# A change to a kernel

A Trainium2 kernel in raw Bass. Each change is traced through the code before it is run; then its result is given, and at the end why.

## The inputs

The reference program's inputs, by name, type and shape:

~~~text
x: float32 [4, 512, 256]
ctx_1024: float32 [4, 512, 256]
g_xattn: float32 [1]
g_ffn: float32 [1]
L0_xattn_Wq: float32 [256, 256]
L0_xattn_bq: float32 [256]
L0_xattn_Wk: float32 [256, 256]
L0_xattn_bk: float32 [256]
L0_xattn_Wv: float32 [256, 256]
L0_xattn_bv: float32 [256]
L0_xattn_Wo: float32 [256, 256]
L0_xattn_bo: float32 [256]
L0_ffn_w_router: float32 [256, 8]
L0_ffn_fc1_w: float32 [8, 256, 512]
L0_ffn_fc2_w: float32 [8, 256, 256]
L0_ffn_gate_w: float32 [256, 512]
L0_ffn_up_w: float32 [256, 512]
L0_ffn_down_w: float32 [512, 256]
~~~

## The kernel

This version passes the check below. Parts that the changes do not touch are left out, as marked.

~~~python
from contextlib import ExitStack
import concourse.bass as bass
from concourse import mybir
P = 128
ALU = mybir.AluOpType
ACT = mybir.ActivationFunctionType
AX = mybir.AxisListType
F32 = mybir.dt.float32
BF16 = mybir.dt.bfloat16
U32 = mybir.dt.uint32
I32 = mybir.dt.int32
def flamingo_layer(nc, x, ctxT, g_xattn, g_ffn, WqT, bq, WkT, bk, WvT, bv, WoT, bo,
                   w_router, fc1_w, fc2_w, gate_w, up_w, down_w, out):
    B, S, D = x.shape
    H = 16
    DK = D // H
    T = B * S
    NT = T // P
    TB = S // P
    DC = D // P
    E = fc1_w.shape[0]
    I2 = fc1_w.shape[2]
    IE = I2 // 2
    ISH = gate_w.shape[1]
    IC = ISH // P
    G = 4
    NG = H // G
    GROUPS = B * NG
    TERMS = 6
    Q_PART = [0, 1, 2, 0, 1, 0]
    K_PART = [0, 0, 0, 1, 1, 2]
    KS = TERMS * DK
    KM = KS + 2
    VW = 2 * DK
    VS = DK + 1
    VROW = (H - 1) * VS + VW
    SLOTS = (2 * T + E * (P - 1)) // P
    UN = 3
    assert SLOTS % UN == 0
    PASSES = SLOTS // UN
    EPS = 1e-5
    q_scr = nc.dram_tensor("q_parts", (B, 3, D, S), BF16, kind="Internal").ap()
    k_scr = nc.dram_tensor("k_parts", (B, 3, D, S), BF16, kind="Internal").ap()
    CAP = T + P
    SPARE = SLOTS - 2 * T // P
    ROWS = E * CAP + SPARE * P
    slot_x = nc.dram_tensor("slot_x", (ROWS, D), F32, kind="Internal").ap()
    slot_y = nc.dram_tensor("slot_y", (SLOTS * P, D), F32, kind="Internal").ap()
    with ExitStack() as stack:
        def sb(name, shape, dt=F32):
            return stack.enter_context(nc.sbuf_tensor(name, shape, dt))
        def sem(name):
            return stack.enter_context(nc.semaphore(name))
        def sems(name, n):
            return [sem(f"{name}{i}") for i in range(n)]
        ident = sb("ident", [P, P])
        before = sb("before", [P, P])
        less = sb("less", [P, 2, P], BF16)
        ones = sb("ones", [P, P])
        W = {n: sb(f"w_{n}", [P, DC, D]) for n in "qkvo"}
        wr = sb("wr", [P, DC, E])
# ... lines 62 to 66 left out
        bias_sc = sb("bias_sc", [P, 2, DC])
# ... lines 68 to 72 left out
        X = sb("X", [P, NT, D])
        CH = sb("CH", [P, NT, D])
        ZERO = sb("ZERO", [P, D])
# ... lines 76 to 82 left out
        R3 = sb("R3", [P, 8192])
        R4 = sb("R4", [P, NT * VROW + 1024])
        PS = stack.enter_context(nc.psum_tensor("PS", [P, 8, 512], F32))
        fc1 = R3[:, :].rearrange("p (c e n) -> p c e n", c=DC, e=E)
        XN = R2[:, 0:2048].rearrange("p (s t d) -> p s t d", s=2, t=TB)
        XNT = R2[:, 2048:4096].rearrange("p (s c n) -> p s c n", s=2, c=DC)
        CT = R2[:, 4096:6144].rearrange("p (s c n) -> p s c n", s=2, c=DC)
        QP = R3[:, 5120:8192].bitcast(BF16).rearrange("p (j a n) -> p j a n", j=4, a=3)
        QS = [R1[:, 1024 * g:1024 * (g + 1)].bitcast(BF16).rearrange("p (h n) -> p h n", h=G) for g in range(NG)]
        KST = [R1[:, 4096 + 1024 * g:4096 + 1024 * (g + 1)].bitcast(BF16).rearrange("p (h n) -> p h n", h=G)
               for g in range(NG)]
        PT = R2[:, :].rearrange("p (k h n) -> p k h n", k=TB, h=G)
        VA = R4[:, 0:NT * VROW].rearrange("p (t w) -> p t w", t=NT)
        OT = [R4[:, NT * VROW + 512 * i:NT * VROW + 512 * (i + 1)] for i in range(2)]
# ... lines 97 to 99 left out
        CTT = R4[:, 0:2048].rearrange("p (s c n) -> p s c n", s=2, c=DC)
        H2T = R1[:, 0:4096].rearrange("p (c n) -> p c n", c=DC)
        SG = R2[:, 4096:5120].rearrange("p (s n) -> p s n", s=2)
        HS = R1[:, 4096:8192].rearrange("p (s c n) -> p s c n", s=2, c=IC)
        XG = R4[:, 0:768].rearrange("p (s d) -> p s d", s=UN)
        XGT = R4[:, 768:1536].rearrange("p (s d) -> p s d", s=UN)
        HE = R4[:, 1536:2304].rearrange("p (s d) -> p s d", s=UN)
        HET = R4[:, 2304:3072].rearrange("p (s d) -> p s d", s=UN)
        SE = R2[:, 5120:5888].rearrange("p (s d) -> p s d", s=UN)
        YE = R2[:, 5888:6656].rearrange("p (s d) -> p s d", s=UN)
        NGA = 8
        GA = R3[:, 0:2 * NGA * D].rearrange("p (s k d) -> p s k d", s=NGA, k=2)
        FO = R3[:, 4096:4096 + NGA * D].rearrange("p (s d) -> p s d", s=NGA)
        LG = sb("LG", [P, NT, E])
# ... lines 114 to 120 left out
        OH = sb("OH", [P, NT, 2, E])
        OHS = sb("OHS", [P, NT, E])
        PRE = sb("PRE", [P, NT + 1, E])
        RK = sb("RK", [P, TB, E])
        PM = sb("PM", [P, NT, 2, E])
# ... lines 126 to 141 left out
        w_in = {n: sem(f"w_in_{n}") for n in ("q", "k", "v", "o", "router", "shared", "fc1", "fc2", "bias", "small")}
        x_in = sems("x_in", B)
        ct_in = sems("ct_in", 2)
        const_ready, consts = sem("const_ready"), sem("consts")
        scaled = sem("scaled")
        ln_stats, ln_mv, ln_ve, ln_rstd = sem("ln_stats"), sem("ln_mv"), sem("ln_ve"), sem("ln_rstd")
        xn_ready, xt_done, xnt_ready = sem("xn_ready"), sem("xt_done"), sem("xnt_ready")
        qk_done, v_done = sem("qk_done"), sem("v_done")
        less_ready = sem("less_ready")
        q1_ready, q2_ready, q3_ready = (sem(n) for n in ("q1_ready", "q2_ready", "q3_ready"))
        less1_done, less2_done = sem("less1_done"), sem("less2_done")
        qp_out = sems("qp_out", 4)
        va_ready = sem("va_ready")
        va_ones = sem("va_ones")
        ld_group = sems("ld_group", NG)
        kones = sem("kones")
# ... lines 158 to 179 left out
        def wait(eng, s, n):
            if not isinstance(n, int) or n > 0:
                eng.wait_ge(s, n)
        def over_slots(eng, step):
            for it in range(2):
                for u in range(UN):
                    step(it, u, it == 0, False)
            with eng.Fori(2, PASSES - 1) as it:
                for u in range(UN):
                    step(it, u, False, False)
            for u in range(UN):
                step(PASSES - 1, u, False, True)
        EARLY = 4 * G
        def smax_schedule(i, kt):
            s = 4 * i + 6 + kt
            return s if s < GROUPS * G else None
        OUT_AT = TB + 1
        M2_AT = 2 * TB + 2
        BE = B - 2
        COMBINED = ((0, 1, 2, 2), (2, 2, 2, 0))
        TAIL = TB * GROUPS - 6
        USERS = [("ctx_t", 0, 0), ("ctx_t", 0, 1), ("wo", 0, 0), ("wo", 0, 1), ("ctx_t", 1, 0), ("ctx_t", 1, 1),
# ... lines 202 to 206 left out
        def bank(kind, b, part=0):
            return 3 + USERS.index((kind, b, part)) % 3
        def gu_bank(n, k):
            if n % 2 == 0:
                return k
            return (2, 6)[k] if n < IC else 2 + k
        def qk_bank(b, j):
            return 2 + j if b < B - 1 or j < 2 else j - 2
        def smax_bank(n):
            if n < 6:
                return 7
            return (4, 5, 7)[(n - 6) % 3] if n < EARLY else 3 + n % 3
        def v_bank(t):
            return 0 if t // 2 else 6
        def early_count(b, j):
            if b < 2:
                return 0
            return 1 if b == 2 else 2
        def ctt(b, c):
            return CTT[:, b % 2, c, :]
# ... lines 227 to 236 left out
            def store_parts(b):
                for j in range(4):
                    dst = k_scr if j < 2 else q_scr
                    sp.wait_ge(q3_ready, 4 * b + j + 1)
                    sp.dma_start(dst[b, :, (j % 2) * P:(j % 2 + 1) * P, :].rearrange("a p n -> p a n"), QP[:, j, :, :])\
                      .then_inc(qp_out[j], 16)
            def parts_stored(b):
                for j in range(4):
                    sp.wait_ge(qp_out[j], 16 * (b + 1))
            def load_group(i):
                b, g = divmod(i, NG)
                if i >= NG:
                    sp.wait_ge(st_done, G * TB * (i - NG + 1))
                rows = slice(g * G * DK, (g + 1) * G * DK)
                for t in range(TERMS):
                    sp.dma_start(QS[g][t * DK:(t + 1) * DK, :, :],
                                 q_scr[b, Q_PART[t], rows, :].rearrange("(h d) n -> d h n", h=G)).then_inc(ld_group[g], 16)
                    sp.dma_start(KST[g][t * DK:(t + 1) * DK, :, :],
                                 k_scr[b, K_PART[t], rows, :].rearrange("(h d) n -> d h n", h=G)).then_inc(ld_group[g], 16)
            def load_max(i):
                for part, s in ((0, m1_ready), (1, m2_ready)):
                    sp.wait_ge(s, i + 1)
                    sp.dma_start(QS[i % NG][KS + part:KS + part + 1, :, :].rearrange("p h n -> p (h n)"),
                                 mparts[:, i % 2, part, :]).then_inc(m_in[i % 2], 16)
# ... lines 261 to 294 left out
            def rows_at(register, last):
                return bass.ds(sp.snap(register, min_val=0, max_val=last), P)
# ... lines 297 to 307 left out
            def slot_dmas(it, u, first, last):
                j = it * UN + u
                if not last:
                    sp.reg_load(load_row[u], row[0:1, bass.ds(j + UN, 1)])
                    sp.wait_ge(xg_t, j + 1)
                    sp.dma_start(XG[:, u, :], slot_x[rows_at(load_row[u], ROWS - P), :]).then_inc(xg_in[u], 16)
                if not (first and u < 2):
                    store_result(j - 2, (u - 2) % UN)
            def store_result(j, u):
                sp.wait_ge(y_ready, j + 1)
                sp.dma_start(slot_y[bass.ds(j * P, P), :], YE[:, u, :]).then_inc(y_out[u], 16)
# ... lines 319 to 328 left out
        def _(pool):
            nc.gpsimd.memset(ident[:, :], 0.0).then_inc(const_ready, 1)
            nc.gpsimd.memset(before[:, :], 1.0).then_inc(const_ready, 1)
            nc.gpsimd.memset(ones[:, :], 1.0).then_inc(consts, 1)
            nc.gpsimd.memset(minus_half[:, :], -0.5).then_inc(consts, 1)
            nc.gpsimd.memset(ZERO[:, :], 0.0).then_inc(zero_ready, 1)
            pool.wait_ge(const_ready, 2)
            nc.gpsimd.affine_select(out=ident[:, :], in_=ident[:, :], compare_op=ALU.not_equal, fill=1.0, base=0,
                                    pattern=[[-1, P]], channel_multiplier=1).then_inc(consts, 1)
            nc.gpsimd.affine_select(out=before[:, :], in_=before[:, :], compare_op=ALU.is_gt, fill=0.0, base=0,
                                    pattern=[[1, P]], channel_multiplier=-1).then_inc(consts, 1)
            nc.gpsimd.iota(io8[:, :], [[1, E]], base=0, channel_multiplier=0,
                           allow_small_or_imprecise_dtypes=True).then_inc(consts, 1)
            nc.gpsimd.iota(io16[:, :], [[P, NT]], base=0, channel_multiplier=0,
                           allow_small_or_imprecise_dtypes=True).then_inc(consts, 1)
            nc.gpsimd.iota(io40[:, :], [[1, SLOTS]], base=0, channel_multiplier=0,
                           allow_small_or_imprecise_dtypes=True).then_inc(consts, 1)
            nc.gpsimd.iota(ecap[:, :], [[CAP, E]], base=0, channel_multiplier=0,
                           allow_small_or_imprecise_dtypes=True).then_inc(consts, 1)
            nc.gpsimd.memset(PRE[:, 0, :], 0.0).then_inc(consts, 1)
            nc.gpsimd.memset(VA[:, :, :], 1.0).then_inc(va_ones, 1)
            pool.wait_ge(consts, 3)
            nc.gpsimd.tensor_scalar(less[:, 0, :], ident[:, :], -1.0, None, ALU.mult).then_inc(less_ready, 1)
            nc.gpsimd.tensor_scalar(less[:, 1, :], ident[:, :], -4.0, None, ALU.mult).then_inc(less_ready, 1)
            pool.wait_ge(va_ones, 1)
            for b in range(B):
                pool.wait_ge(ln_ve, b + 1)
                sl = slice(b * TB, (b + 1) * TB)
                nc.gpsimd.tensor_tensor(rstd[:, sl], var_eps[:, sl], minus_half[:, sl], ALU.pow).then_inc(ln_rstd, 1)
            for g in range(NG):
                pool.wait_ge(kones, g) if g else pool.wait_ge(ln_rstd, B)
                nc.gpsimd.memset(KST[g][KS:KM, :, :], 1.0).then_inc(kones, 1)
            pool.wait_ge(kones, NG)
            def rstd_second(b):
                pool.wait_ge(ln_ve, B + b + 1)
                sl = slice(b * TB, (b + 1) * TB)
                nc.gpsimd.tensor_tensor(rstd[:, sl], var_eps[:, sl], minus_half[:, sl], ALU.pow).then_inc(ln_rstd, 1)
            def scatter(b):
                pool.wait_ge(placed, b + 1)
                for t in range(b * TB, (b + 1) * TB):
                    for k in range(2):
                        nc.gpsimd.indirect_dma_start(slot_x, bass.IndirectOffsetOnAxis(ap=pos[:, t, k:k + 1], axis=0),
                                                     CH[:, t, :], None).then_inc(scattered, 16)
            pool.wait_ge(xn_ready, NT)
            pool.wait_ge(tg_bo_ready, 1)
            for t in range(NT):
                nc.gpsimd.tensor_tensor(X[:, t, :], X[:, t, :], tg_bo[:, :], ALU.add).then_inc(x_biased, 1)
            for b in range(B - 1):
                rstd_second(b)
            scatter(0)
            rstd_second(B - 1)
            for b in range(1, B):
                scatter(b)
            pool.wait_ge(pos_y_ready, 1)
            for u in range(UN):
                pool.wait_ge(y_out[u], 16 * (SLOTS // UN))
            for t in range(NT):
                for k in range(2):
                    if t >= NGA:
                        pool.wait_ge(fo_ready, t - NGA + 1)
                    nc.gpsimd.indirect_dma_start(GA[:, t % NGA, k, :], None, slot_y,
                                                 bass.IndirectOffsetOnAxis(ap=pos_y[:, t, k:k + 1], axis=0))\
                        .then_inc(ga_in[2 * (t % NGA) + k], 16)
        @block.scalar
        def _(act):
            act.dma_start(X[:, 0:TB, :], x[0].rearrange("(t p) d -> p t d", p=P)).then_inc(x_in[0], 16)
            for t_, src in ((bias_qk[:, 0, :], bq), (bias_qk[:, 1, :], bk), (bv_row[:, :], bv.partition_broadcast(P))):
                act.dma_start(t_, src).then_inc(w_in["bias"], 16)
            act.dma_start(X[:, TB:2 * TB, :], x[1].rearrange("(t p) d -> p t d", p=P)).then_inc(x_in[1], 16)
            for t_, src in ((gates[:, 0:1], g_xattn), (gates[:, 1:2], g_ffn), (bo_row[:, :], bo)):
                act.dma_start(t_, src.partition_broadcast(P)).then_inc(w_in["small"], 16)
            act.wait_ge(w_in["bias"], 48)
            nc.scalar.activation(bias_sc[:, 0, :], bias_qk[:, 0, :], ACT.Copy, scale=0.25).then_inc(scaled, 1)
            nc.scalar.activation(bias_sc[:, 1, :], bias_qk[:, 1, :], ACT.Copy).then_inc(scaled, 1)
            act.wait_ge(scaled, 2)
            def xnt_copy(b):
                if b >= 2:
                    act.wait_ge(qk_done, 4 * (b - 1))
                for c in range(DC):
                    act.wait_ge(xt_done, 2 * b + c + 1)
                    nc.scalar.copy(XNT[:, b % 2, c, :], PS[:, c, :]).then_inc(xnt_ready, 1)
            def bias_of(j):
                return bias_sc[:, 1 - j // 2, j % 2:j % 2 + 1]
            def scale_of(j):
                return 1.0 if j < 2 else 0.25
            def first_part(b, j):
                act.wait_ge(qk_done, 4 * b + j + 1)
                if b:
                    act.wait_ge(qp_out[j], 16 * b)
                nc.scalar.activation(QP[:, j, 0, :], PS[:, qk_bank(b, j), :], ACT.Identity, bias=bias_of(j),
                                     scale=scale_of(j)).then_inc(q1_ready, 1)
            def second_part(b, j):
                act.wait_ge(less1_done, 4 * b + j + 1)
                nc.scalar.activation(QP[:, j, 1, :], PS[:, qk_bank(b, j), :], ACT.Identity, bias=bias_of(j),
                                     scale=scale_of(j)).then_inc(q2_ready, 1)
            for b in range(B):
                for j in range(4):
                    if j == 1 and b == 0:
# ... lines 427 to 436 left out
                second_part(b, 3)
            act.wait_ge(w_in["small"], 48)
            nc.scalar.activation(tg[:, :], gates[:, :], ACT.Tanh).then_inc(scaled, 1)
            def m_first(i):
                act.wait_ge(mt_done, i + 1)
                if i >= 2:
                    act.wait_ge(m_in[i % 2], 32 * (i // 2))
                nc.scalar.copy(mparts[:, i % 2, 0, :], PS[0:G * TB, 7, 0:P]).then_inc(m1_ready, 1)
            def out_copy(i):
                act.wait_ge(pv_done, TB * (i + 1))
                if i >= 2:
                    act.wait_ge(ot_t, i - 1)
                nc.scalar.copy(OT[i % 2], PS[:, 6, :]).then_inc(ot_ready, 1)
            def ctt_first(b):
                act.wait_ge(ct_t, 2 * b + 1)
                if b >= 2:
                    act.wait_ge(wo_done, 2 * (b - 1))
                nc.scalar.copy(ctt(b, 0), PS[:, bank("ctx_t", b, 0), :]).then_inc(ctt_ready[0], 1)
            def h2t_first(b):
                act.wait_ge(h2_t, 2 * b + 1)
                nc.scalar.copy(H2T[:, 0, b * S:(b + 1) * S], PS[:, bank("h2_t", b, 0), :]).then_inc(h2t_ready[0], 1)
            for i in range(GROUPS):
                if i == 0:
# ... lines 460 to 478 left out
            def silu(b, c):
                n = IC * b + c
                act.wait_ge(gu_done, n + 1)
                if n >= 2:
                    act.wait_ge(hs_ready, n - 1)
                nc.scalar.activation(SG[:, n % 2, :], PS[:, gu_bank(n, 0), :], ACT.Silu).then_inc(silu_ready, 1)
# ... lines 485 to 498 left out
            act.wait_ge(xg_t, 1)
            nc.scalar.copy(XGT[:, 0, :], PS[:, 0, 0:D]).then_inc(xgt_ready, 1)
            def hidden_copy(j, u):
                act.wait_ge(he_t, j + 1)
                nc.scalar.copy(HET[:, u, :], PS[:, 4, 0:IE]).then_inc(het_ready, 1)
            def slot_acts(it, u, first, last):
                j = it * UN + u
                act.wait_ge(h1_done, j + 1)
                wait(act, he_ready, j - UN + 1)
                nc.scalar.activation(SE[:, u, :], PS[:, 1 + u, 0:IE], ACT.Silu).then_inc(se_ready, 1)
                if not (last and u == UN - 1):
                    act.wait_ge(xg_t, j + 2)
                    nc.scalar.copy(XGT[:, (u + 1) % UN, :], PS[:, 0, 0:D]).then_inc(xgt_ready, 1)
                if not (first and u == 0):
                    hidden_copy(j - 1, (u - 1) % UN)
# ... lines 514 to 519 left out
        def _(dve):
            def layernorm(b, n0):
                sl = slice(b * TB, (b + 1) * TB)
                for t in range(TB):
                    nc.vector.bn_stats(stats[:, b * TB + t, :], X[:, b * TB + t, :]).then_inc(ln_stats, 1)
                dve.wait_ge(ln_stats, 4 * (n0 + b + 1))
                for t in range(TB):
                    nc.vector.bn_aggr(mv[:, b * TB + t, :], stats[:, b * TB + t, :]).then_inc(ln_mv, 1)
                dve.wait_ge(ln_mv, 4 * (n0 + b + 1))
                nc.vector.tensor_scalar(var_eps[:, sl], mv[:, sl, 1], EPS, None, ALU.add).then_inc(ln_ve, 1)
            def normalise(b, n0, dst, ready):
                dve.wait_ge(ln_rstd, n0 + b + 1)
                for t in range(TB):
                    tt = b * TB + t
                    nc.vector.tensor_scalar(dst(t), X[:, tt, :], mv[:, tt, 0:1], rstd[:, tt:tt + 1],
                                            ALU.subtract, ALU.mult).then_inc(ready, 1)
            def one_max(n):
                s, qt = divmod(n, TB)
                i, j = divmod(s, G)
                dve.wait_ge(smax_done, n + 1)
                if n % 16 == 0 and i >= 2:
                    dve.wait_ge(mt_done, i - 1)
                nc.vector.tensor_reduce(nmax[:, i % 2, j * TB + qt:j * TB + qt + 1], PS[:, smax_bank(n), :], AX.X,
                                        ALU.max, negate=True).then_inc(max_ready, 1)
            early = iter(range(EARLY))
            def early_max(count):
                for _ in range(count):
                    one_max(next(early))
            def third_part(b, j):
                dve.wait_ge(less2_done, 4 * b + j + 1)
                nc.vector.tensor_scalar(QP[:, j, 2, :], PS[:, qk_bank(b, j), :], 1.0 if j < 2 else 0.25,
                                        bias_sc[:, 1 - j // 2, j % 2:j % 2 + 1], ALU.mult, ALU.add).then_inc(q3_ready, 1)
            dve.wait_ge(x_in[0], 16)
            layernorm(0, 0)
            dve.wait_ge(w_in["bias"], 48)
            dve.wait_ge(scaled, 2)
            dve.wait_ge(va_ones, 1)
            for b in range(B):
                if 0 < b < B - 1:
                    dve.wait_ge(xt_done, 2 * b)
                    normalise(b + 1, 0, lambda t: XN[:, (b + 1) % 2, t, :], xn_ready)
                for t in range(TB):
                    if b and t in (1, 2):
                        third_part(b - 1, t + 1)
                    dve.wait_ge(v_done, 2 * b + t // 2 + 1)
                    nc.vector.tensor_tensor(
                        VA[:, b * TB + t, 0:H * VS].rearrange("p (h w) -> p h w", w=VS)[:, :, 0:DK],
                        PS[:, v_bank(t), (t % 2) * D:(t % 2 + 1) * D].rearrange("p (h w) -> p h w", w=DK),
                        bv_row[:, :].rearrange("p (h w) -> p h w", w=DK), ALU.add).then_inc(va_ready, 1)
                    early_max(b // 3)
                if b == 0:
# ... lines 571 to 576 left out
                    layernorm(b + 2, 0)
                early_max(early_count(b, 0))
                early_max(early_count(b, 1))
                third_part(b, 0)
                early_max(early_count(b, 2))
                third_part(b, 1)
                early_max(early_count(b, 3))
            for j in (2, 3):
                third_part(B - 1, j)
            def head_max(s):
                for qt in range(TB):
                    one_max(TB * s + qt)
            def m_second(i):
                dve.wait_ge(m1_ready, i + 1)
                nc.vector.tensor_tensor(mparts[:, i % 2, 1, :], PS[0:G * TB, 7, 0:P], mparts[:, i % 2, 0, :],
                                        ALU.subtract).then_inc(m2_ready, 1)
            def denominators(i):
                dve.wait_ge(ot_t, i + 1)
                if i >= 2:
                    dve.wait_ge(ctx_ready, i - 1)
                o = PS[:, 7, :].rearrange("p (q h w) -> p q h w", q=TB, h=G)
                nc.vector.reciprocal(rden[:, i % 2, :, :], o[:, :, :, DK]).then_inc(rden_ready, 1)
            def head_out(i):
                b, g = divmod(i, NG)
                dve.wait_ge(rden_ready, i + 1)
                o = PS[:, 7, :].rearrange("p (q h w) -> p q h w", q=TB, h=G)
                nc.vector.tensor_tensor(
                    CH[:, b * TB:(b + 1) * TB, g * G * DK:(g + 1) * G * DK].rearrange("p q (h w) -> p q h w", h=G),
                    o[:, :, :, 0:DK], rden[:, i % 2, :, :].unsqueeze(3).to_broadcast([P, TB, G, DK]),
                    ALU.mult).then_inc(ctx_ready, 1)
            dve.wait_ge(w_in["small"], 48)
            dve.wait_ge(scaled, 3)
            nc.vector.tensor_scalar(tg_bo[:, :], bo_row[:, :], tg[:, 0:1], None, ALU.mult).then_inc(tg_bo_ready, 1)
            def ctt_second(b):
                dve.wait_ge(ct_t, 2 * b + 2)
                if b >= 2:
                    dve.wait_ge(wo_done, 2 * (b - 1))
                nc.vector.tensor_copy(ctt(b, 1), PS[:, bank("ctx_t", b, 1), :]).then_inc(ctt_ready[1], 1)
            def residual(b):
                dve.wait_ge(x_biased, TB * (b + 1))
                for h in range(2):
                    dve.wait_ge(wo_done, 2 * b + h + 1)
                    tt = slice(b * TB + 2 * h, b * TB + 2 * h + 2)
                    nc.vector.scalar_tensor_tensor(out=X[:, tt, :], in0=PS[:, bank("wo", b, h), :].rearrange("p (t d) -> p t d", t=2),
                                                   scalar=tg[:, 0:1], in1=X[:, tt, :], op0=ALU.mult, op1=ALU.add)\
                        .then_inc(x1_ready, 1)
            def statistics(b):
                dve.wait_ge(x1_ready, 2 * b + 2)
                layernorm(b, B)
            def h2t_second(b):
                dve.wait_ge(h2_t, 2 * b + 2)
                dve.wait_ge(st_done, G * TB * (GROUPS - 1 + b // 2))
                nc.vector.tensor_copy(H2T[:, 1, b * S:(b + 1) * S], PS[:, bank("h2_t", b, 1), :]).then_inc(h2t_ready[1], 1)
            def logits(b):
                dve.wait_ge(lg_done, b + 1)
                nc.vector.tensor_copy(LG[:, b * TB:(b + 1) * TB, :],
                                      PS[:, bank("router", b), 0:TB * E].rearrange("p (t e) -> p t e", t=TB)).then_inc(lg_ready, 1)
            def hidden(b, c):
                n = IC * b + c
                dve.wait_ge(silu_ready, n + 1)
                if b >= 2:
                    dve.wait_ge(down_done, 2 * (b - 1))
                nc.vector.tensor_tensor(HS[:, b % 2, c, :], SG[:, n % 2, :], PS[:, gu_bank(n, 1), :], ALU.mult)\
                    .then_inc(hs_ready, 1)
            def shared_out(b, h):
                dve.wait_ge(down_done, 2 * b + h + 1)
                tt = slice(b * TB + 2 * h, b * TB + 2 * h + 2)
                nc.vector.scalar_tensor_tensor(out=X[:, tt, :], in0=PS[:, 6 + h, :].rearrange("p (t d) -> p t d", t=2),
                                               scalar=tg[:, 1:2], in1=X[:, tt, :], op0=ALU.mult, op1=ALU.add)\
                    .then_inc(base_ready, 1)
            chain = [0]
            def step(ins):
                chain[0] += 1
                ins.then_inc(dve_route, 1)
                dve.wait_ge(dve_route, chain[0])
            def many(instructions):
                for ins in instructions:
                    chain[0] += 1
                    ins.then_inc(dve_route, 1)
                dve.wait_ge(dve_route, chain[0])
# ... lines 657 to 673 left out
            def place(b):
                sl = slice(b * TB, (b + 1) * TB)
                dve.wait_ge(ranked, b + 1)
                step(nc.vector.tensor_tensor(RK[:, :, :], PS[:, bank("rank", b), 0:TB * E].rearrange("p (t e) -> p t e", t=TB),
                                             ecap[:, :].unsqueeze(1).to_broadcast([P, TB, E]), ALU.add))
                step(nc.vector.tensor_tensor(PM[:, sl, :, :], OH[:, sl, :, :],
                                             RK[:, :, :].unsqueeze(2).to_broadcast([P, TB, 2, E]), ALU.mult))
                step(nc.vector.tensor_reduce(posf[:, sl, :], PM[:, sl, :, :], AX.X, ALU.add))
                nc.vector.tensor_copy(pos[:, sl, :], posf[:, sl, :]).then_inc(placed, 1)
                dve.wait_ge(placed, b + 1)
# ... lines 684 to 706 left out
            def place_results():
                step(nc.vector.tensor_tensor(shift[:, 0, :], tl[:, 3, :], tl[:, 0, :], ALU.subtract))
                step(nc.vector.scalar_tensor_tensor(out=shift[:, 1, :], in0=shift[:, 0, :], scalar=float(P), in1=ecap[:, :],
                                                    op0=ALU.mult, op1=ALU.subtract))
                step(nc.vector.tensor_tensor(PM[:, :, :, :].rearrange("p t k e -> p (t k) e"), OH[:, :, :, :].rearrange("p t k e -> p (t k) e"),
                                             shift[:, 1, :].unsqueeze(1).to_broadcast([P, 2 * NT, E]), ALU.mult))
                step(nc.vector.tensor_reduce(back[:, :, :], PM[:, :, :, :], AX.X, ALU.add))
                nc.vector.tensor_tensor(pos_y[:, :, :], posf[:, :, :], back[:, :, :], ALU.add).then_inc(pos_y_ready, 1)
# ... lines 715 to 735 left out
            def normalised(b):
                normalise(b, B, lambda t: CH[:, b * TB + t, :], h2_ready)
# ... lines 738 to 797 left out
            def slot_result(it, u):
                dve.wait_ge(y_done, it * UN + u + 1)
                wait(dve, y_out[u], it * 16)
                nc.vector.tensor_copy(YE[:, u, :], PS[:, 5 + u, 0:D]).then_inc(y_ready, 1)
            def slot_products(it, u, first, last):
                j = it * UN + u
                dve.wait_ge(se_ready, j + 1)
                wait(dve, he_t, j - UN + 1)
                nc.vector.tensor_tensor(HE[:, u, :], SE[:, u, :], PS[:, 1 + u, IE:I2], ALU.mult).then_inc(he_ready, 1)
                if u == UN - 1:
                    slot_result(it, 0)
                elif not first:
                    slot_result(it - 1, u + 1)
# ... lines 811 to 813 left out
            def combine(t):
                n = t % NGA
                dve.wait_ge(ga_in[2 * n], 16 * (t // NGA + 1))
                dve.wait_ge(ga_in[2 * n + 1], 16 * (t // NGA + 1))
                dve.wait_ge(base_ready, 2 * (t // TB + 1))
                nc.vector.scalar_tensor_tensor(out=X[:, t, :], in0=GA[:, n, 0, :], scalar=scg[:, 0, t:t + 1],
                                               in1=X[:, t, :], op0=ALU.mult, op1=ALU.add).then_inc(fo1, 1)
                dve.wait_ge(fo1, t + 1)
                if t >= NGA:
                    dve.wait_ge(fo_out[n], 16 * (t // NGA))
                nc.vector.scalar_tensor_tensor(out=FO[:, n, :], in0=GA[:, n, 1, :], scalar=scg[:, 1, t:t + 1],
                                               in1=X[:, t, :], op0=ALU.mult, op1=ALU.add).then_inc(fo_ready, 1)
            done = iter(range(NT))
            for b, tiles_after in zip(range(BE, B), COMBINED):
# ... lines 828 to 839 left out
        def _(pe):
            mm = nc.tensor.matmul
            pe.wait_ge(consts, 3)
            def rows_transpose(b):
                for c in range(DC):
                    pe.wait_ge(xn_ready, TB * (b + 1))
                    if b:
                        pe.wait_ge(xnt_ready, 2 * b)
                    pe.wait_ge(va_ready, TB * max(b, 1))
                    for t in range(TB):
                        last = nc.tensor.transpose(PS[:, c, t * P:(t + 1) * P], XN[:, b % 2, t, c * P:(c + 1) * P], ident[:, :])
                    last.then_inc(xt_done, 1)
            def scores_for_max(n):
                s, qt = divmod(n, TB)
                i, j = divmod(s, G)
                b, g = divmod(i, NG)
                if j == 0 and qt == 0:
                    pe.wait_ge(ld_group[g], 16 * 2 * TERMS * (b + 1))
                if n == 0:
                    pe.wait_ge(va_ready, 2 * TB)
                if 1 <= n < 6:
                    pe.wait_ge(max_ready, n)
                if n in (6, 7):
                    pe.wait_ge(q3_ready, 4 * (B - 1))
                if n == 8:
                    pe.wait_ge(max_ready, 6)
                if 9 <= n < EARLY:
                    pe.wait_ge(max_ready, n - 2)
                if n >= EARLY:
                    pe.wait_ge(max_ready, max(n - 2, EARLY))
                if n == EARLY + 2:
                    pe.wait_ge(q3_ready, 4 * (B - 1) + 2)
                mm(PS[:, smax_bank(n), :], QS[g][0:KS, j, qt * P:(qt + 1) * P], KST[g][0:KS, j, :],
                   start=True, stop=True).then_inc(smax_done, 1)
            early = iter(range(EARLY))
            def early_scores(count):
                for _ in range(count):
                    scores_for_max(next(early))
            def less_first(b, j):
                pe.wait_ge(q1_ready, 4 * b + j + 1)
                mm(PS[:, qk_bank(b, j), :], less[:, j // 2, :], QP[:, j, 0, :], start=False, stop=True, skip_group_check=True).then_inc(less1_done, 1)
            def less_second(b, j):
                pe.wait_ge(q2_ready, 4 * b + j + 1)
                mm(PS[:, qk_bank(b, j), :], less[:, j // 2, :], QP[:, j, 1, :], start=False, stop=True, skip_group_check=True).then_inc(less2_done, 1)
            pe.wait_ge(less_ready, 2)
            for b in range(B):
                s = b % 2
                pe.wait_ge(w_in["v"], 16)
                pe.wait_ge(ct_in[s], 16 * (b // 2 + 1))
                for t in range(TB):
# ... lines 890 to 894 left out
                                  W["v"][:, c, :], start=(c == 0), stop=(c == DC - 1))
                    if t % 2:
                        last.then_inc(v_done, 1)
                    if b and t == 0:
                        less_first(b - 1, 3)
                        less_second(b - 1, 2)
                    if b and t == 1:
                        less_second(b - 1, 3)
                    early_scores(b // 3)
                for j in range(4):
                    if j == 1 and b == 0:
# ... lines 906 to 908 left out
                    if j == 2:
                        pe.wait_ge(xnt_ready, 2 * (b + 1))
                    if b:
                        pe.wait_ge(q3_ready, 4 * (b - 1) + j + 1)
                    if b == B - 1 and j == 2:
                        pe.wait_ge(va_ready, TB * B)
                    pe.wait_ge(w_in["k" if j < 2 else "q"], 16)
                    w, src = (W["k"], CT) if j < 2 else (W["q"], XNT)
                    for c in range(DC):
                        last = mm(PS[:, qk_bank(b, j), :], w[:, c, (j % 2) * P:(j % 2 + 1) * P], src[:, s, c, :],
                                  start=(c == 0), stop=(c == DC - 1))
                    last.then_inc(qk_done, 1)
                    if j:
                        less_first(b, j - 1)
                    if j >= 2:
                        less_second(b, j - 2)
                    early_scores(early_count(b, j))
            less_first(B - 1, 3)
            less_second(B - 1, 2)
            less_second(B - 1, 3)
            def max_transpose(i):
                pe.wait_ge(max_ready, TB * G * (i + 1))
                if i == 0:
                    pe.wait_ge(va_ready, TB * B)
                if i >= 2:
                    pe.wait_ge(ctx_ready, i - 1)
                nc.tensor.transpose(PS[0:G * TB, 7, 0:P], nmax[:, i % 2, :], ident[:, :]).then_inc(mt_done, 1)
            def values(i, kt):
                b, g = divmod(i, NG)
                pe.wait_ge(exp_done, G * (TB * i + kt + 1))
                if kt == 0 and i:
                    pe.wait_ge(ot_ready, i)
                if kt == 0 and i == 0:
                    pe.wait_ge(va_ready, TB * B)
                for j in range(G):
                    last = mm(PS[32 * j:32 * j + VW, 6, :], VA[:, b * TB + kt, (g * G + j) * VS:(g * G + j) * VS + VW], PT[:, kt, j, :],
                              start=(kt == 0), stop=(kt == TB - 1), tile_position=(0, 32 * j))
                last.then_inc(pv_done, 1)
            def out_transpose(i):
                pe.wait_ge(ot_ready, i + 1)
                pe.wait_ge(m2_ready, min(i + 2, GROUPS))
                wait(pe, ctx_ready, i)
                for qt in range(TB):
                    last = nc.tensor.transpose(PS[:, 7, qt * P:(qt + 1) * P], OT[i % 2][:, qt * P:(qt + 1) * P], ident[:, :])
                last.then_inc(ot_t, 1)
# ... lines 954 to 969 left out
            def ctx_transpose(b):
                pe.wait_ge(ctx_ready, NG * (b + 1))
                for c in range(DC):
                    bank_free("ctx_t", b, c)
                    for t in range(TB):
                        last = nc.tensor.transpose(PS[:, bank("ctx_t", b, c), t * P:(t + 1) * P],
                                                   CH[:, b * TB + t, c * P:(c + 1) * P], ident[:, :])
                    last.then_inc(ct_t, 1)
            def out_projection(b):
                pe.wait_ge(w_in["o"], 16)
                for c in range(DC):
                    pe.wait_ge(ctt_ready[c], b + 1)
                for h in range(2):
                    bank_free("wo", b, h)
                    for t in range(2):
                        for c in range(DC):
                            last = mm(PS[:, bank("wo", b, h), t * D:(t + 1) * D],
                                      ctt(b, c)[:, (2 * h + t) * P:(2 * h + t + 1) * P],
                                      W["o"][:, c, :], start=(c == 0), stop=(c == DC - 1))
                    last.then_inc(wo_done, 1)
            def h2_transpose(b):
                pe.wait_ge(h2_ready, TB * (b + 1))
                for c in range(DC):
                    bank_free("h2_t", b, c)
                    for t in range(TB):
                        last = nc.tensor.transpose(PS[:, bank("h2_t", b, c), t * P:(t + 1) * P],
                                                   CH[:, b * TB + t, c * P:(c + 1) * P], ident[:, :])
                    last.then_inc(h2_t, 1)
            def router(b):
                pe.wait_ge(w_in["router"], 16)
                for c in range(DC):
                    pe.wait_ge(h2t_ready[c], b + 1)
                bank_free("router", b)
                for t in range(TB):
                    for c in range(DC):
                        last = mm(PS[:, bank("router", b), t * E:(t + 1) * E], H2T[:, c, b * S + t * P:b * S + (t + 1) * P], wr[:, c, :],
                                  start=(c == 0), stop=(c == DC - 1))
                last.then_inc(lg_done, 1)
            def rank(b):
                sl = slice(b * TB, (b + 1) * TB)
                at = PS[:, bank("rank", b), 0:TB * E]
                pe.wait_ge(chosen, b + 1)
                bank_free("rank", b)
                mm(at, before[:, :], OHS[:, sl, :].rearrange("p t e -> p (t e)"), start=True, stop=False)
                mm(at, ones[:, :], PRE[:, sl, :].rearrange("p t e -> p (t e)"), start=False, stop=True).then_inc(ranked, 1)
            def tail(n):
                if n == 0:
# ... lines 1017 to 1026 left out
                if n == 5:
                    router(0)
                    out_projection(2)
            pe.wait_ge(consts, 9)
            max_transpose(0)
            for n in range(EARLY, 6 * TB):
                scores_for_max(n)
            pe.wait_ge(q3_ready, 4 * B)
            for i in range(GROUPS):
                b, g = divmod(i, NG)
                pe.wait_ge(m_in[i % 2], 32 * (i // 2 + 1))
                if i < NG:
                    pe.wait_ge(kones, g + 1)
                def scores(kt, j):
                    n = G * (TB * i + kt) + j
                    if n >= 3:
                        pe.wait_ge(exp_done, n - 2)
                    mm(PS[:, n % 3, :], KST[g][0:KM, j, kt * P:(kt + 1) * P], QS[g][0:KM, j, :],
                       start=True, stop=True).then_inc(st_done, 1)
                for kt in range(TB):
                    s = smax_schedule(i, kt)
# ... lines 1048 to 1071 left out
            def gate_up(b, c):
                n = IC * b + c
                if n == 0:
                    pe.wait_ge(w_in["shared"], 48)
                    pe.wait_ge(exp_done, G * TB * GROUPS)
                if n == 1:
# ... lines 1078 to 1090 left out
            def down(b):
                pe.wait_ge(hs_ready, IC * (b + 1))
                pe.wait_ge(ctx_ready, GROUPS)
                for t in range(TB):
                    if b:
                        pe.wait_ge(base_ready, 2 * (b - 1) + t // 2 + 1)
                    for c in range(IC):
                        last = mm(PS[:, 6 + t // 2, (t % 2) * D:(t % 2 + 1) * D], HS[:, b % 2, c, t * P:(t + 1) * P],
                                  wdown[:, c, :], start=(c == 0), stop=(c == IC - 1))
                    if t % 2:
                        last.then_inc(down_done, 1)
            def count():
                pe.wait_ge(placed, B)
                bank_free("count", 0)
                mm(PS[:, bank("count", 0), 0:E], ones[:, :], PRE[:, NT, :], start=True, stop=True).then_inc(counted, 1)
# ... lines 1106 to 1133 left out
            def expert_of(register):
                return bass.ds(pe.snap(register, min_val=0, max_val=E - 1), 1)
            def transpose_rows(it, u):
                pe.wait_ge(xg_in[u], (it + 1) * 16)
                wait(pe, xgt_ready, it * UN + u)
                for c in range(DC):
                    last = nc.tensor.transpose(PS[:, 0, c * P:(c + 1) * P], XG[:, u, c * P:(c + 1) * P], ident[:, :])
                last.then_inc(xg_t, 1)
            def transpose_hidden(j, u):
                pe.wait_ge(he_ready, j + 1)
                wait(pe, het_ready, j)
                for c in range(IE // P):
                    last = nc.tensor.transpose(PS[:, 4, c * P:(c + 1) * P], HE[:, u, c * P:(c + 1) * P], ident[:, :])
                last.then_inc(he_t, 1)
            def second_product(j, u):
                e = expert_of(expert2[u])
                pe.wait_ge(het_ready, j + 1)
                wait(pe, y_ready, j - UN + 1)
                for c in range(IE // P):
                    last = mm(PS[:, 5 + u, 0:D], HET[:, u, c * P:(c + 1) * P], fc2[:, c, e, :],
                              start=(c == 0), stop=(c == IE // P - 1))
                last.then_inc(y_done, 1)
# ... lines 1156 to 1193 left out
_INS = ['x', 'ctx_1024T', 'g_xattn', 'g_ffn', 'WqT', 'bq', 'WkT', 'bk', 'WvT', 'bv', 'WoT', 'bo',
        'w_router', 'fc1_w', 'fc2_w', 'gate_w', 'up_w', 'down_w']
def kernel(**inputs):
# ... lines 1197 to 1200 left out
    B, S, D = a['x'].shape
# ... lines 1202 to 1212 left out
    for name, v in zip(_INS, laid):
        v = _np.ascontiguousarray(v)
        arrays[f"in_{name}_dram"] = v
        args.append(nc.dram_tensor(f"in_{name}_dram", v.shape, mybir.dt.from_np(v.dtype), kind="ExternalInput").ap())
    args.append(nc.dram_tensor("out_dram", (B, S, D), F32, kind="ExternalOutput").ap())
# ... lines 1218 to 1221 left out
~~~

## The check

Each version is built for the chip and then run in the instruction-level simulator with its race detector on. The run must end, and the outputs must be finite and agree with the reference within bounds. A version can fail by a data race, a semaphore race, a deadlock, NaN or inf, wrong values, a read of memory that it has not written, or a refusal by the build. The simulator fills memory that was never written with NaN and refuses most reads of bytes that still belong to an earlier tile.

## Change 1, to the kernel above

~~~diff
--- before.py
+++ after.py
@@ -55,7 +55,6 @@
             return [sem(f"{name}{i}") for i in range(n)]
         ident = sb("ident", [P, P])
         before = sb("before", [P, P])
-        less = sb("less", [P, 2, P], BF16)
         ones = sb("ones", [P, P])
         W = {n: sb(f"w_{n}", [P, DC, D]) for n in "qkvo"}
         wr = sb("wr", [P, DC, E])
@@ -87,6 +86,7 @@
         XN = R2[:, 0:2048].rearrange("p (s t d) -> p s t d", s=2, t=TB)
         XNT = R2[:, 2048:4096].rearrange("p (s c n) -> p s c n", s=2, c=DC)
         CT = R2[:, 4096:6144].rearrange("p (s c n) -> p s c n", s=2, c=DC)
+        REST = R3[:, 0:2048].rearrange("p (j n) -> p j n", j=4)
         QP = R3[:, 5120:8192].bitcast(BF16).rearrange("p (j a n) -> p j a n", j=4, a=3)
         QS = [R1[:, 1024 * g:1024 * (g + 1)].bitcast(BF16).rearrange("p (h n) -> p h n", h=G) for g in range(NG)]
         KST = [R1[:, 4096 + 1024 * g:4096 + 1024 * (g + 1)].bitcast(BF16).rearrange("p (h n) -> p h n", h=G)
@@ -147,9 +147,9 @@
         ln_stats, ln_mv, ln_ve, ln_rstd = sem("ln_stats"), sem("ln_mv"), sem("ln_ve"), sem("ln_rstd")
         xn_ready, xt_done, xnt_ready = sem("xn_ready"), sem("xt_done"), sem("xnt_ready")
         qk_done, v_done = sem("qk_done"), sem("v_done")
-        less_ready = sem("less_ready")
+        wq_scaled = sem("wq_scaled")
         q1_ready, q2_ready, q3_ready = (sem(n) for n in ("q1_ready", "q2_ready", "q3_ready"))
-        less1_done, less2_done = sem("less1_done"), sem("less2_done")
+        rest_ready = sem("rest_ready")
         qp_out = sems("qp_out", 4)
         va_ready = sem("va_ready")
         va_ones = sem("va_ones")
@@ -347,18 +347,26 @@
                            allow_small_or_imprecise_dtypes=True).then_inc(consts, 1)
             nc.gpsimd.memset(PRE[:, 0, :], 0.0).then_inc(consts, 1)
             nc.gpsimd.memset(VA[:, :, :], 1.0).then_inc(va_ones, 1)
-            pool.wait_ge(consts, 3)
-            nc.gpsimd.tensor_scalar(less[:, 0, :], ident[:, :], -1.0, None, ALU.mult).then_inc(less_ready, 1)
-            nc.gpsimd.tensor_scalar(less[:, 1, :], ident[:, :], -4.0, None, ALU.mult).then_inc(less_ready, 1)
+            pool.wait_ge(consts, 2)
             pool.wait_ge(va_ones, 1)
-            for b in range(B):
+            def rstd_first(b):
                 pool.wait_ge(ln_ve, b + 1)
                 sl = slice(b * TB, (b + 1) * TB)
                 nc.gpsimd.tensor_tensor(rstd[:, sl], var_eps[:, sl], minus_half[:, sl], ALU.pow).then_inc(ln_rstd, 1)
-            for g in range(NG):
-                pool.wait_ge(kones, g) if g else pool.wait_ge(ln_rstd, B)
-                nc.gpsimd.memset(KST[g][KS:KM, :, :], 1.0).then_inc(kones, 1)
-            pool.wait_ge(kones, NG)
+            def third_part(b, j):
+                pool.wait_ge(q2_ready, 4 * b + j + 1)
+                nc.gpsimd.tensor_tensor(QP[:, j, 2, :], REST[:, j, :], QP[:, j, 1, :], ALU.subtract).then_inc(q3_ready, 1)
+            rstd_first(0)
+            rstd_first(1)
+            for b in range(B):
+                if b + 2 < B:
+                    rstd_first(b + 2)
+                for j in range(4):
+                    third_part(b, j)
+                pool.wait_ge(q3_ready, 4 * (b + 1))
+                nc.gpsimd.memset(KST[b][KS:KM, :, :], 1.0).then_inc(kones, 1)
+                pool.wait_ge(kones, b + 1)
+            assert NG == B
             def rstd_second(b):
                 pool.wait_ge(ln_ve, B + b + 1)
                 sl = slice(b * TB, (b + 1) * TB)
@@ -401,6 +409,9 @@
             nc.scalar.activation(bias_sc[:, 0, :], bias_qk[:, 0, :], ACT.Copy, scale=0.25).then_inc(scaled, 1)
             nc.scalar.activation(bias_sc[:, 1, :], bias_qk[:, 1, :], ACT.Copy).then_inc(scaled, 1)
             act.wait_ge(scaled, 2)
+            act.wait_ge(w_in["q"], 16)
+            for c in range(DC):
+                nc.scalar.activation(W["q"][:, c, :], W["q"][:, c, :], ACT.Copy, scale=0.25).then_inc(wq_scaled, 1)
             def xnt_copy(b):
                 if b >= 2:
                     act.wait_ge(qk_done, 4 * (b - 1))
@@ -409,18 +420,15 @@
                     nc.scalar.copy(XNT[:, b % 2, c, :], PS[:, c, :]).then_inc(xnt_ready, 1)
             def bias_of(j):
                 return bias_sc[:, 1 - j // 2, j % 2:j % 2 + 1]
-            def scale_of(j):
-                return 1.0 if j < 2 else 0.25
             def first_part(b, j):
                 act.wait_ge(qk_done, 4 * b + j + 1)
                 if b:
                     act.wait_ge(qp_out[j], 16 * b)
                 nc.scalar.activation(QP[:, j, 0, :], PS[:, qk_bank(b, j), :], ACT.Identity, bias=bias_of(j),
-                                     scale=scale_of(j)).then_inc(q1_ready, 1)
+                                     scale=1.0).then_inc(q1_ready, 1)
             def second_part(b, j):
-                act.wait_ge(less1_done, 4 * b + j + 1)
-                nc.scalar.activation(QP[:, j, 1, :], PS[:, qk_bank(b, j), :], ACT.Identity, bias=bias_of(j),
-                                     scale=scale_of(j)).then_inc(q2_ready, 1)
+                act.wait_ge(rest_ready, 4 * b + j + 1)
+                nc.scalar.copy(QP[:, j, 1, :], REST[:, j, :]).then_inc(q2_ready, 1)
             for b in range(B):
                 for j in range(4):
                     if j == 1 and b == 0:
@@ -545,10 +553,13 @@
             def early_max(count):
                 for _ in range(count):
                     one_max(next(early))
-            def third_part(b, j):
-                dve.wait_ge(less2_done, 4 * b + j + 1)
-                nc.vector.tensor_scalar(QP[:, j, 2, :], PS[:, qk_bank(b, j), :], 1.0 if j < 2 else 0.25,
-                                        bias_sc[:, 1 - j // 2, j % 2:j % 2 + 1], ALU.mult, ALU.add).then_inc(q3_ready, 1)
+            def rest(b, j):
+                dve.wait_ge(q1_ready, 4 * b + j + 1)
+                if b:
+                    dve.wait_ge(q3_ready, 4 * (b - 1) + j + 1)
+                nc.vector.scalar_tensor_tensor(out=REST[:, j, :], in0=PS[:, qk_bank(b, j), :],
+                                               scalar=bias_sc[:, 1 - j // 2, j % 2:j % 2 + 1], in1=QP[:, j, 0, :],
+                                               op0=ALU.add, op1=ALU.subtract).then_inc(rest_ready, 1)
             dve.wait_ge(x_in[0], 16)
             layernorm(0, 0)
             dve.wait_ge(w_in["bias"], 48)
@@ -560,7 +571,7 @@
                     normalise(b + 1, 0, lambda t: XN[:, (b + 1) % 2, t, :], xn_ready)
                 for t in range(TB):
                     if b and t in (1, 2):
-                        third_part(b - 1, t + 1)
+                        rest(b - 1, t + 1)
                     dve.wait_ge(v_done, 2 * b + t // 2 + 1)
                     nc.vector.tensor_tensor(
                         VA[:, b * TB + t, 0:H * VS].rearrange("p (h w) -> p h w", w=VS)[:, :, 0:DK],
@@ -577,12 +588,12 @@
                     layernorm(b + 2, 0)
                 early_max(early_count(b, 0))
                 early_max(early_count(b, 1))
-                third_part(b, 0)
+                rest(b, 0)
                 early_max(early_count(b, 2))
-                third_part(b, 1)
+                rest(b, 1)
                 early_max(early_count(b, 3))
             for j in (2, 3):
-                third_part(B - 1, j)
+                rest(B - 1, j)
             def head_max(s):
                 for qt in range(TB):
                     one_max(TB * s + qt)
@@ -860,7 +871,7 @@
                 if 1 <= n < 6:
                     pe.wait_ge(max_ready, n)
                 if n in (6, 7):
-                    pe.wait_ge(q3_ready, 4 * (B - 1))
+                    pe.wait_ge(rest_ready, 4 * (B - 1))
                 if n == 8:
                     pe.wait_ge(max_ready, 6)
                 if 9 <= n < EARLY:
@@ -868,20 +879,13 @@
                 if n >= EARLY:
                     pe.wait_ge(max_ready, max(n - 2, EARLY))
                 if n == EARLY + 2:
-                    pe.wait_ge(q3_ready, 4 * (B - 1) + 2)
+                    pe.wait_ge(rest_ready, 4 * (B - 1) + 2)
                 mm(PS[:, smax_bank(n), :], QS[g][0:KS, j, qt * P:(qt + 1) * P], KST[g][0:KS, j, :],
                    start=True, stop=True).then_inc(smax_done, 1)
             early = iter(range(EARLY))
             def early_scores(count):
                 for _ in range(count):
                     scores_for_max(next(early))
-            def less_first(b, j):
-                pe.wait_ge(q1_ready, 4 * b + j + 1)
-                mm(PS[:, qk_bank(b, j), :], less[:, j // 2, :], QP[:, j, 0, :], start=False, stop=True, skip_group_check=True).then_inc(less1_done, 1)
-            def less_second(b, j):
-                pe.wait_ge(q2_ready, 4 * b + j + 1)
-                mm(PS[:, qk_bank(b, j), :], less[:, j // 2, :], QP[:, j, 1, :], start=False, stop=True, skip_group_check=True).then_inc(less2_done, 1)
-            pe.wait_ge(less_ready, 2)
             for b in range(B):
                 s = b % 2
                 pe.wait_ge(w_in["v"], 16)
@@ -895,11 +899,6 @@
                                   W["v"][:, c, :], start=(c == 0), stop=(c == DC - 1))
                     if t % 2:
                         last.then_inc(v_done, 1)
-                    if b and t == 0:
-                        less_first(b - 1, 3)
-                        less_second(b - 1, 2)
-                    if b and t == 1:
-                        less_second(b - 1, 3)
                     early_scores(b // 3)
                 for j in range(4):
                     if j == 1 and b == 0:
@@ -909,23 +908,19 @@
                     if j == 2:
                         pe.wait_ge(xnt_ready, 2 * (b + 1))
                     if b:
-                        pe.wait_ge(q3_ready, 4 * (b - 1) + j + 1)
+                        pe.wait_ge(rest_ready, 4 * (b - 1) + j + 1)
                     if b == B - 1 and j == 2:
                         pe.wait_ge(va_ready, TB * B)
-                    pe.wait_ge(w_in["k" if j < 2 else "q"], 16)
+                    if j < 2:
+                        pe.wait_ge(w_in["k"], 16)
+                    else:
+                        pe.wait_ge(wq_scaled, DC)
                     w, src = (W["k"], CT) if j < 2 else (W["q"], XNT)
                     for c in range(DC):
                         last = mm(PS[:, qk_bank(b, j), :], w[:, c, (j % 2) * P:(j % 2 + 1) * P], src[:, s, c, :],
                                   start=(c == 0), stop=(c == DC - 1))
                     last.then_inc(qk_done, 1)
-                    if j:
-                        less_first(b, j - 1)
-                    if j >= 2:
-                        less_second(b, j - 2)
                     early_scores(early_count(b, j))
-            less_first(B - 1, 3)
-            less_second(B - 1, 2)
-            less_second(B - 1, 3)
             def max_transpose(i):
                 pe.wait_ge(max_ready, TB * G * (i + 1))
                 if i == 0:
@@ -1031,7 +1026,7 @@
             max_transpose(0)
             for n in range(EARLY, 6 * TB):
                 scores_for_max(n)
-            pe.wait_ge(q3_ready, 4 * B)
+            pe.wait_ge(rest_ready, 4 * B)
             for i in range(GROUPS):
                 b, g = divmod(i, NG)
                 pe.wait_ge(m_in[i % 2], 32 * (i // 2 + 1))
~~~

### Trace

1. The hunks, in order.
   - Tensor `less` goes.
   - View `REST` is added: R3[:, 0:2048] fp32, four slices of 512.
   - Semaphores `less_ready`, `less1_done`, `less2_done` go; `wq_scaled`, `rest_ready` come.
   - Pool: the `consts` wait is 2, not 3. `rstd_first` is spread out, `third_part` writes QP part 2 there, and each KST memset follows its batch.
   - Scalar: W["q"] is scaled by 0.25 in place, `first_part` uses scale 1.0, and `second_part` copies REST.
   - Vector: `rest` replaces `third_part` at the same places.
   - PE: the subtracting matmuls go, bank waits move from `q3_ready` to `rest_ready`, and q products wait for `wq_scaled`.

2. Space and views. `less` was [128, 2, 128] bf16, 512 bytes a partition, and it is gone. REST adds no storage. REST covers R3 columns 0..2047 and QP columns 5120..8191, so the two are disjoint. Who else holds columns 0..2047? `fc1` spans all of R3 (2·8·512 = 8192), and GA (0..4095) serves the final combine. The fc1 load lies in the left-out SP lines. QP also lies under fc1, so a load of the whole view must follow the QP stores, and those wait for `q3_ready`, which comes after every REST read. A load of the first half alone at an earlier time cannot be excluded from the printed lines.

3. Arithmetic. For q, the scaled weights give 0.25·x·W in PSUM, and `bias_sc[:, 0]` is already 0.25·bq. j = 0, 1 select bias index 1 (k); j = 2, 3 select index 0 (q). Then q1 = bf16(PSUM + bias), REST = (PSUM + bias) − q1, q2 = bf16(REST), q3 = bf16(REST − q2). The removed matrices −1 and −4 formed the same differences, and a power-of-two scale loses nothing here. The three parts represent the same number.

4. W["q"]. Scalar waits `w_in["q"]` ≥ 16, writes two slices and raises `wq_scaled` to 2 = DC. PE reads it for j ≥ 2 only after `wq_scaled` ≥ 2. Could the new early wait starve Scalar? Its own printed DMAs and bias work precede it. PE's v and k products for b = 0 do not use `wq_scaled`, so a load held behind them would still come. No printed line makes the q load depend on later Scalar work.

5. REST, first trip b = 0, j = 0. `first_part` raises q1_ready to 1. Vector waits for that, reads bank 2 and QP part 0, writes REST[0], and rest_ready is 1. Scalar copies it, q2_ready is 1. Pool waits q2_ready ≥ 1, subtracts, q3_ready is 1. Each reader follows its writer through a semaphore.
   Middle trip b = 2, j = 1: `rest` waits q3_ready ≥ 6, so Pool's read for b = 1 is done, and Scalar's read preceded it through q2. Last trip b = 3, j = 3: the wait is q3_ready ≥ 12.
   All four semaphores count in order 4b + j: Vector emits (b,0), (b,1), then (b,2), (b,3) in the next batch or after the loop.

6. QP reuse. Does Pool overwrite part 2 while the old store reads it? Pool has no `qp_out` wait. `first_part(b, j)` waits qp_out[j] ≥ 16·b, and Pool is downstream of it through q1, rest and q2. SP waits q3_ready ≥ 4b + j + 1, which also covers parts 0 and 1 by the same chain. That ordering holds both ways.

7. PSUM banks. Scalar now reads a q/k bank once and Vector reads it last, ordered by q1_ready; `second_part` reads SBUF only. PE for batch b waits rest_ready ≥ 4(b−1)+j+1 before rewriting the bank.
   Scores n = 6, 7 take banks 4 and 5 after rest_ready ≥ 12, which is rest(2, 3). n = 18 takes bank 3 after rest_ready ≥ 14, which is rest(3, 1). The attention scores take banks 0, 1, 2 after rest_ready ≥ 16, past rest(3, 0), (3, 2) and (3, 3). With n = 16 and 17 on banks 4 and 5, the batch 3 parts in banks 0..3 are untouched.

8. Operand legality. Pool's subtract has REST, QP and QP, all SBUF; the Trainium skill (PSUM) forbids GpSimd any PSUM operand, and this one has none. Vector's `scalar_tensor_tensor` has one PSUM tensor, one SBUF tensor and an SBUF [P,1] scalar, within the limit of one PSUM tensor input. Scalar writes SBUF bf16. The removed `start=False` accumulation leaves every q/k group opening with start at c == 0.

9. Pool's constants. The increments of `consts` run ones, minus_half, ident, so 2 includes minus_half, the only constant `rstd_first` needs. Pool increments this semaphore alone and its queue is FIFO. The explicit wait suits the Trainium skill's GPSIMD page, which asks for a semaphore wait across cores. New neighbours `third_part` and memset touch different bytes: QP and KST rows 96..97.

10. Does Pool's new order make a cycle? Sequence: rstd 0, 1, 2, third(0, 0..3), memset KST[0], rstd 3, third(1, ·), and so on. rstd 2 needs layernorm(2), which Vector issues in b = 0 before rest(0, 0). Vector's normalise(2) in b = 1 needs ln_rstd 3, already ahead of third(0, ·). rstd 3 needs layernorm(3), in Vector's b = 1 before rest(1, 0). Normalise(3) in b = 2 needs ln_rstd 4; Pool reaches it after third(0, 3), whose rest(0, 3) is in Vector's b = 1 at t = 2. No cycle there.

11. Scalar against Vector. Scalar's second_part(b, 3) waits for rest(b, 3), which Vector issues in b + 1 at t = 2 after the v products for t = 0, 1; PE's printed lines for those need no later Scalar work. For b = 3, rest(3, 0) follows maxima 8..11, whose scores PE issues after j = 0 and 1. rest(3, 1) follows maxima 12, 13, issued after j = 2, so xnt_copy(3) must precede second_part(3, 1). The Scalar loop body is left out; if second_part(b, 1) follows first_part(b, 2), as the removed PE order (less_first(b, 1) after the j = 2 product) suits, xnt is already consumed. For n = 6, rest(2, 3) needs only q1 = 12 and q3 = 8, both earlier.

12. KST ones. Pool memsets KST[b] after q3_ready ≥ 4(b+1); kones reaches 4 after q3_ready 16. Attention score i < 4 waits kones ≥ g + 1. The max products read rows 0..95 only, and the group DMAs write rows 0..95, so nothing overlaps the later memset. B = 4 matches NG = 4 in the assert, as GROUPS counts four groups a batch and the loops name `KST[b]`.

13. Weighing. No fault follows from the printed lines. The riskiest new access is Vector's rewrite of REST[j], closed by `dve.wait_ge(q3_ready, 4 * (b - 1) + j + 1)`. The remaining doubts are the unseen fc1 load time over R3[0:2048] and the unseen Scalar loop order. The forecast is a pass.

Verdict before the run: it passes the check (chance of passing: 82 in 100).

### Result

The version passed the check. It also gave the right result on a Trainium2 chip.

## Why change 1 passed

A near version failed with a data race:

~~~text
RaceCondition: Serialization hazard (Pool instruction with Q7 core 6 writing SBUF partitions 96-111 then Pool instruction with Q7 core 0 writing SBUF partitions 96-111): the earlier instruction is Pool instruction #38 and engine Pool is only synchronized with Pool instructions through #34 when the current instruction issues; two Q7 cores both reading, or both writing, the same 16 SBUF partitions at the same time can corrupt data and hang the Pool engine (seen on trn2 hardware). Make the Pool engine wait for the earlier instruction's completion before it issues the current one.
Earlier instruction:
[cut]
~~~

From that version to this one:

~~~diff
--- before.py
+++ after.py
@@ -364,8 +364,8 @@
                 for j in range(4):
                     third_part(b, j)
-            for g in range(NG):
-                pool.wait_ge(kones, g) if g else pool.wait_ge(ln_rstd, B)
-                nc.gpsimd.memset(KST[g][KS:KM, :, :], 1.0).then_inc(kones, 1)
-            pool.wait_ge(kones, NG)
+                pool.wait_ge(q3_ready, 4 * (b + 1))
+                nc.gpsimd.memset(KST[b][KS:KM, :, :], 1.0).then_inc(kones, 1)
+                pool.wait_ge(kones, b + 1)
+            assert NG == B
             def rstd_second(b):
                 pool.wait_ge(ln_ve, B + b + 1)
~~~

The place most easily broken is Pool's mix of `third_part` and the KST memset. The subtract spans 128 partitions from partition 0, so core 6 writes partitions 96–111. The memset of `KST[b][KS:KM, :, :]` starts at partition 96 (KS = 6·16), so its core 0 writes there. Different bytes do not help: the message states that two cores both writing the same 16 partitions at once can corrupt data and hang the engine. The Trainium skill (GPSIMD) states that consecutive Pool instructions are no barrier between cores.

`pool.wait_ge(q3_ready, 4 * (b + 1))` makes Pool wait for that batch's four subtracts before the memset. `pool.wait_ge(kones, b + 1)` makes the next `rstd_first` or `third_part` wait for the memset.

The near version put all memsets after the loop, and its first one waited only on `ln_rstd`. The message's #38 is likely `third_part(3, 3)` and #34 `third_part(2, 3)`: `rest(3, 3)` waits `q3_ready` ≥ 12, so through `rest_ready` and `q2_ready` Pool knew of batch 2 but not of batch 3's four subtracts. In the old kernel `ln_rstd` ≥ B covered the `pow` instructions just before the memsets.

The trace in hindsight. The forecast was right. The closest was step 9, which compared the right neighbours but closed on "touch different bytes: QP and KST rows 96..97". That is true, yet the rule in the message concerns partitions 96–111, written by core 6 of one instruction and core 0 of the other. Step 12 quotes the `q3_ready` and `kones` waits only for PE's and the buffers' sake, so the real risk was not closed, and step 13 named REST instead. Steps 5 to 7 and 11 recount correctly. Step 2 left the fc1 load open and step 11 guessed at the left-out Scalar loop; the passing run shows no fault from either, and the chip run gave the right result.

To carry over. When work is moved to Pool next to an instruction that starts at another partition, map each instruction's cores from its own start partition and check for a completion wait on both sides, even where the bytes differ.
